# A change to a kernel

A Trainium2 kernel in raw Bass. Each change is traced through the code before it is run; then its result is given, and at the end why.

## The inputs

From the reference program:

~~~python
kernel_name = 'mk_early_fusion_d2_tok_img768_r4_1d703c'
~~~

The reference program's inputs, by name, type and shape:

~~~text
x: float32 [32, 3, 128, 128]
txt: float32 [32, 32, 192]
L0_tok_weight: float32 [192, 3, 16, 16]
L0_tok_move_bias: float32 [3]
L0_attn_Wq: float32 [192, 192]
L0_attn_bq: float32 [192]
L0_attn_Wk: float32 [192, 192]
L0_attn_bk: float32 [192]
L0_attn_Wv: float32 [192, 192]
L0_attn_bv: float32 [192]
L0_attn_Wo: float32 [192, 192]
L0_attn_bo: float32 [192]
L0_ffn_slots: float32 [64, 192]
L0_ffn_scale: float32 [64]
L0_ffn_fc1_weight: float32 [64, 192, 768]
L0_ffn_fc1_bias: float32 [64, 768]
L0_ffn_fc2_weight: float32 [64, 768, 192]
L0_ffn_fc2_bias: float32 [64, 192]
L0_ffn_norm_weight: float32 [192]
L1_attn_Wq: float32 [192, 192]
L1_attn_Wk: float32 [192, 192]
L1_attn_Wv: float32 [192, 192]
L1_ffn_Wr: float32 [192, 8]
L1_ffn_W1: float32 [8, 192, 768]
L1_ffn_b1: float32 [8, 768]
L1_ffn_W2: float32 [8, 768, 192]
L1_ffn_b2: float32 [8, 192]
~~~

## The kernel

This version passes the check below. Parts that the changes do not touch are left out, as marked.

~~~python
from contextlib import ExitStack
import numpy as np
import concourse.bass as bass
from concourse import mybir
F32 = mybir.dt.float32
BF16 = mybir.dt.bfloat16
F32R = mybir.dt.float32r
ALU = mybir.AluOpType
ACT = mybir.ActivationFunctionType
AX = mybir.AxisListType
B = 32
T_IMG, T_TXT = 64, 32
T = T_IMG + T_TXT
D = 192
HALF = D // 2
PATCH, CIN = 16, 3
KP = CIN * PATCH * PATCH
KC = KP // 128
NH, DH = 12, 16
HH = NH // 2
HPAD = 32
HG = 128 // HPAD
NG = NH // HG
# ... lines 24 to 38 stand in the diff
    eng.wait_ge(sem, b * per + per)
def reused(eng, sem, b, depth, per=1):
    if not isinstance(b, int) or b >= depth:
        eng.wait_ge(sem, b * per - (depth - 1) * per)
def steps(eng, n, stages, unroll=UNROLL, depth=UNROLL):
    last = max(lag for _, lag in stages)
    first = -(-(last + depth) // unroll) * unroll
    for t in range(first):
        for stage, lag in stages:
            if t >= lag:
                stage(t - lag, (t - lag) % unroll)
    end = n // unroll
    with eng.Fori(first // unroll, end) as j:
        for u in range(unroll):
# ... lines 53 to 63 left out
class Prog:
# ... lines 65 to 67 left out
    def phase_sem(self, name):
        s = self.nc.alloc_semaphore(name)
        self.live.append(s)
# ... lines 71 to 75 left out
def build(nc, A):
    with ExitStack() as ctx:
        g = Prog(nc)
        def sem(name):
            return ctx.enter_context(nc.semaphore(name))
        def sb(name, shape, dt=F32):
            return ctx.enter_context(nc.sbuf_tensor(name, shape, dt))
        g.ident = sb("ident", [128, 128])
        g.idx = sb("idx", [128, NTILES], mybir.dt.uint32)
# ... lines 85 to 104 stand in the diff
            def small(name, shape):
                return norms.enter_context(nc.sbuf_tensor(name, shape, F32))
            g.stats = small("stats", [T, B, 6])
            g.rstd = small("rstd", [T, B])
            g.nmr = small("nmr", [T, B])
            g.lnt = small("lnt", [T, 4, B])
# ... lines 111 to 116 stand in the diff
                    def weight(name, shape):
                        return weights.enter_context(nc.sbuf_tensor("a_" + name, shape, F32))
                    g.a0 = dict(wqk=weight("wqk", [HALF + 1, 2, 2 * D]), wv=weight("wv", [HALF + 1, 2, D]),
                                wo=weight("wo", [128, NG, D]), bo=weight("bo", [T, D]), hmask=weight("hmask", [HALF, HH]),
                                sl=weight("sl", [NS, D]), sl_scale=weight("sl_scale", [NS, 1]))
# ... lines 122 to 126 left out
            g.lg = small("t_lg", [T, B, NE])
            g.colsum = small("t_colsum", [T, NE])
# ... lines 129 to 135 left out
def layernorm_scale(eng_v, eng_s, g, s):
    st = g.stats
    mean, half_diff, var, sq = (g.lnt[:, i, :] for i in range(4))
    if eng_v is not None:
        v = eng_v
        v.tensor_tensor(mean, st[:, :, 1], st[:, :, 4], ALU.add).then_inc(s, 1)
        v.tensor_tensor(half_diff, st[:, :, 1], st[:, :, 4], ALU.subtract).then_inc(s, 1)
        v.tensor_tensor(var, st[:, :, 2], st[:, :, 5], ALU.add).then_inc(s, 1)
# ... lines 144 to 150 left out
        v.wait_ge(s, 8)
        v.scalar_tensor_tensor(g.nmr[:, :], mean, -0.5, g.rstd[:, :], ALU.mult, ALU.mult).then_inc(s, 1)
        v.wait_ge(s, 9)
# ... lines 154 to 168 stand in the diff
    sp.dma_start(w["sl_scale"][:, :], A["slot_scale"].unsqueeze(1)).then_inc(g.s_slw, 16)
    sp.dma_start(g.nw[:, :], A["norm_w"].unsqueeze(0).broadcast_to([T, D])).then_inc(g.s_slw, 16)
    sp.dma_start(w["wqk"][0:HALF, :, :], A["a0_wqk"][0:D, :].rearrange("(k p) n -> p k n", k=2)).then_inc(g.s_w0, 16)
# ... lines 172 to 175 left out
    sp.dma_start(w["bo"][:, :], A["a0_bo"].unsqueeze(0).broadcast_to([T, D])).then_inc(g.s_w0, 16)
    sp.dma_start(w["hmask"][:, :], A["head_mask"]).then_inc(g.s_w0, 16)
def embed(nc, A, g):
    NT = B * T_IMG
    CH = 512
    NCH = NT // CH
    TPC = CH // 128
    SPC = CH // T_IMG
    NRAW = 3
    with ExitStack() as ctx:
        def sem(name):
# ... lines 187 to 193 stand in the diff
        move = sb("move", [128, KC])
        keep = sb("keep", [128, KC])
        ones = sb("ones_e", [128, 128])
        sf = sb("sf", [128, D])
        s_w, s_txt = sem("e_w"), sem("e_txt")
        s_x = [sem(f"e_x{c}") for c in range(NCH)]
        s_ones, s_wsign, s_wabs, s_sfps, s_sf = (sem(n) for n in ("e_ones", "e_wsign", "e_wabs", "e_sfps", "e_sf"))
        s_sign, s_row, s_edge, s_tile, s_out, s_stats, s_ln = (
            sem(n) for n in ("e_sign", "e_row", "e_edge", "e_tile", "e_out", "e_stats", "e_ln"))
        block = ctx.enter_context(nc.Block())
        @block.sync
        def _(sp):
# ... lines 206 to 208 left out
            for c in range(NCH):
                if c >= NRAW:
                    sp.wait_ge(s_sign, KC * (c - NRAW + 1))
                sp.dma_start(x_raw[:, c % NRAW, :, :],
                             A["x_patches"][:, :, c * CH:(c + 1) * CH].rearrange("k p n -> p k n")).then_inc(s_x[c], 16)
                if c == 0:
                    sp.dma_start(g.h[T_IMG:T, :, :], A["txt"].rearrange("b t d -> t b d")).then_inc(s_txt, 16)
            sp.dma_start(g.ident[:, :], A["ident"]).then_inc(g.s_const, 16)
            load_attention0(sp, A, g)
        @block.gpsimd
        def _(pool):
            pool.memset(ones[:, :], 1.0 / KP).then_inc(s_ones, 1)
            pool.wait_ge(s_w, 48)
            for c in range(NCH):
                item(pool, s_sign, c, KC)
                tok = x_sign[:, :, c * CH:(c + 1) * CH].rearrange("p k (q j) -> p k q j", j=8)[:, :, :, 0]
                row = x_sign[0:CIN * PATCH, 0, c * CH:(c + 1) * CH].rearrange("p (b i j) -> p b i j", i=8, j=8)
                pool.tensor_scalar(row[:, :, 0, :], row[:, :, 0, :], 0.0, None, ALU.mult).then_inc(s_row, 1)
                item(pool, s_row, c)
                pool.tensor_tensor(tok, tok, keep[:, :].unsqueeze(2).broadcast_to([128, KC, CH // 8]),
                                   ALU.mult).then_inc(s_edge, 1)
        @block.scalar
        def _(act):
            act.wait_ge(s_w, 48)
            act.activation(w_sign[:, :, :], w_raw[:, :, :], ACT.Sign).then_inc(s_wsign, 1)
            act.wait_ge(s_wsign, 1)
            act.activation(w_raw[:, :, :], w_raw[:, :, :], ACT.Abs).then_inc(s_wabs, 1)
            for c in range(NCH):
                act.wait_ge(s_x[c], 16)
                for k in range(KC):
                    act.activation(x_sign[:, k, c * CH:(c + 1) * CH], x_raw[:, c % NRAW, k, :],
                                   ACT.Sign, bias=move[:, k:k + 1]).then_inc(s_sign, 1)
            layernorm_scale(None, act, g, s_ln)
# ... lines 242 to 258 left out
        def _(v):
# ... lines 260 to 263 left out
            def scale_tiles(c):
                for u in range(TPC):
                    v.wait_ge(s_tile, c * TPC + u + 1)
                    for i in range(2):
                        b = c * (2 * TPC) + 2 * u + i
                        v.tensor_tensor(g.h[0:T_IMG, bass.ds(b, 1), :],
                                        g.ps[64 * i:64 * i + 64, u, 0:D].unsqueeze(1),
                                        sf[64 * i:64 * i + 64, :].unsqueeze(1), ALU.mult).then_inc(s_out, 1)
            v.wait_ge(s_txt, 16)
            with v.Fori(0, NCH) as c:
                scale_tiles(c)
                v.wait_ge(s_out, c * SPC + (SPC + 2 * TPC))
                for i in range(SPC):
                    v.bn_stats(g.stats[:, bass.ds(c * SPC + i, 1), :].rearrange("p a s -> p (a s)"),
                               g.h[:, bass.ds(c * SPC + i, 1), :].rearrange("p a d -> p (a d)")).then_inc(s_stats, 1)
            v.wait_ge(s_stats, B)
            layernorm_scale(v, None, g, s_ln)
def attention0(nc, A, g):
    with ExitStack() as ctx:
        def sem(name):
            return g.phase_sem("a_" + name)
        def sb(name, shape, dt=F32):
            return ctx.enter_context(nc.sbuf_tensor("a_" + name, shape, dt))
# ... lines 287 to 305 left out
        s_set, s_vset, s_ones = sem("set"), sem("vset"), sem("ones")
        s_xn, s_bo, s_xTp, s_xTs, s_qkp, s_vp, s_qks, s_vs, s_kb = (
            sem(n) for n in ("xn", "bo", "xTp", "xTs", "qkp", "vp", "qks", "vs", "kb"))
        s_sc, s_mx, s_sub, s_exp, s_sum, s_rs, s_rw = (sem(n) for n in ("sc", "mx", "sub", "exp", "sum", "rs", "rw"))
        s_pTp, s_pTs, s_rTp, s_rTs, s_oTp, s_oTs, s_op, s_res, s_st, s_ln = (
            sem(n) for n in ("pTp", "pTs", "rTp", "rTs", "oTp", "oTs", "op", "res", "st", "ln"))
        s_sl, s_slroot, s_slT = (sem(n) for n in ("sl", "slroot", "slT"))
        slT_ps = g.ps[0:HALF, 7, 0:2 * NS].rearrange("p (k s) -> p k s", k=2)
# ... lines 314 to 317 left out
        scores = g.ps[0:T, 3:6, 0:HG * T].rearrange("p r (h t) -> p r h t", t=T)
        bank_pT = [g.ps[0:T, 6 + r % 2, 0:HG * T] for r in range(NG)]
        bank_rT = g.ps[:, 7, 0:NG * T].rearrange("p (r t) -> p r t", t=T)
# ... lines 321 to 328 stand in the diff
            pool.memset(vv[:, :, :, :], 0.0).then_inc(s_vset, 1)
            pool.wait_ge(s_ones, 1)
            pool.memset(xT[HALF:HALF + 1, :, 1, :], 1.0).then_inc(s_set, 1)
            pool.wait_ge(s_w, 7 * 16)
            def add_bias(b, i):
                item(pool, s_xn, b)
                hb = g.h[:, bass.ds(b, 1), :]
                pool.tensor_tensor(hb, hb, bo[:, :].unsqueeze(1), ALU.add).then_inc(s_bo, 1)
            def block_diagonal(b, i):
# ... lines 338 to 340 left out
                for hf in range(2):
                    ins = pool.tensor_tensor(
                        kb[:, k, hf, :, :], qk[:, k, 2 + hf, :].unsqueeze(1).broadcast_to([HALF, HH, T]),
                        hmask[:, :].unsqueeze(2).broadcast_to([HALF, HH, T]), ALU.mult)
                ins.then_inc(s_kb, 1)
            def widen(b, i):
# ... lines 347 to 349 left out
                pool.tensor_tensor(rw[:, k, :, :], rs[:, k, :].unsqueeze(2).broadcast_to([T, NH, HPAD]),
                                   ones[:, :].unsqueeze(2).broadcast_to([T, NH, HPAD]), ALU.mult).then_inc(s_rw, 1)
            steps(pool, B, [(add_bias, 0), (widen, 3), (block_diagonal, 1)])
        @block.scalar
        def _(act):
# ... lines 355 to 359 left out
            def x_copy(b, i):
                item(act, s_xTp, b)
                reused(act, s_vp, b, 2)
                act.activation(xT[0:HALF, i % 2, :, :],
                               bank_x[0:HALF, 0:2 * T].rearrange("p (k t) -> p k t", k=2), ACT.Copy).then_inc(s_xTs, 1)
            def qk_copy(b, i):
# ... lines 366 to 368 left out
                act.activation(qk[:, i % 2, :, :], bank_qk, ACT.Copy).then_inc(s_qks, 1)
            def v_copy(b, i):
                item(act, s_vp, b)
                reused(act, s_oTp, b, 4)
                act.activation(vv[:, i, :, 0:DH],
                               bank_x[0:T, 2 * T:2 * T + D].rearrange("p (h d) -> p h d", d=DH), ACT.Copy).then_inc(s_vs, 1)
# ... lines 375 to 377 left out
            def p_copy(b, rounds):
                for r in rounds:
                    act.wait_ge(s_pTp, b * NG + r + 1)
                    reused(act, s_oTp, b, 1)
                    act.activation(pT[:, r, :, :], bank_pT[r].rearrange("p (h t) -> p h t", t=T),
                                   ACT.Copy).then_inc(s_pTs, 1)
# ... lines 384 to 387 left out
            def r_copy(b, i):
                item(act, s_rTp, b)
                reused(act, s_oTs, b, 1)
                act.activation(rT[:, :, :], bank_rT, ACT.Copy).then_inc(s_rTs, 1)
# ... lines 392 to 395 left out
        def _(v):
# ... lines 397 to 400 left out
            def residual(b, i):
                item(v, s_op, b)
                item(v, s_bo, b)
                hb = g.h[:, bass.ds(b, 1), :]
                v.tensor_tensor(hb, bank_out.unsqueeze(1), hb, ALU.add).then_inc(s_res, 1)
                v.wait_ge(s_res, b + 1)
                v.bn_stats(g.stats[:, bass.ds(b, 1), :].rearrange("p a s -> p (a s)"),
                           hb.rearrange("p a d -> p (a d)")).then_inc(s_st, 1)
# ... lines 409 to 439 left out
        def _(pe):
# ... lines 441 to 476 left out
            def turn(b, i, r):
                for j in range(HG):
                    mm = pe.transpose(bank_pT[r][:, j * T:(j + 1) * T], p[:, i % 2, r * HG + j, :], g.ident[0:T, 0:T])
                mm.then_inc(s_pTp, 1)
# ... lines 481 to 492 left out
            def attend(b, i):
# ... lines 494 to 500 left out
                for r in range(NG):
                    mm = pe.transpose(bank_rT[:, r, :], rw[:, i % 2, r * HG:(r + 1) * HG, :].rearrange("p h w -> p (h w)"),
                                      g.ident[0:T, 0:T])
                mm.then_inc(s_rTp, 1)
                values(b, i, 2).then_inc(s_oTp, 1)
            def output(b, i):
                item(pe, s_oTs, b)
                reused(pe, s_res, b, 1)
                for r in range(NG):
                    mm = pe.matmul(bank_out, oT[:, r, :], wo[:, r, :], start=(r == 0), stop=(r == NG - 1))
                mm.then_inc(s_op, 1)
            steps(pe, B, [(project, 1), (turn_first, 3), (score, 2), (transpose_x, 0), (attend, 3), (output, 4)])
def soft_moe(nc, A, g):
# ... lines 514 to 523 stand in the diff
    NP = B // 2
    CH = 4
    NQ = B // CH
    with ExitStack() as ctx:
        def sem(name):
            return g.phase_sem("d_" + name)
        def sb(name, shape, dt=F32):
            return ctx.enter_context(nc.sbuf_tensor("d_" + name, shape, dt))
# ... lines 532 to 534 left out
        lg = sb("lg", [T, B, NS])
        dm = sb("dm", [NS, 2, CH, T])
        dT = sb("dT", [T, 2, CH, NS])
        cs = sb("cs", [T, 2, 3, CH])
        dsm = sb("dsm", [NS, 2, 3, CH])
# ... lines 540 to 545 left out
        (s_neg, s_u, s_sq, s_xTp, s_xTs, s_raw, s_ms, s_root, s_chain, s_scales, s_lg, s_lgT, s_cmx, s_csub, s_cexp,
         s_csum, s_crs, s_c, s_dmx, s_dsub, s_dexp, s_dsum, s_drs, s_d, s_dTp, s_cTp, s_dTs, s_cTs, s_yp, s_ys) = (
             sem(n) for n in ("neg", "u", "sq", "xTp", "xTs", "raw", "ms", "root", "chain", "scales", "lg", "lgT",
                              "cmx", "csub", "cexp", "csum", "crs", "c", "dmx", "dsub", "dexp", "dsum", "drs", "d",
                              "dTp", "cTp", "dTs", "cTs", "yp", "ys"))
        b_x = [g.ps[0:HALF, i, 0:4 * T].rearrange("p (b k t) -> p b k t", b=2, k=2) for i in range(2)]
# ... lines 552 to 559 stand in the diff
        def chunk(q):
            return slice(q * CH, (q + 1) * CH)
        @block.vector
        def _(v):
# ... lines 564 to 568 left out
            with v.Fori(0, B // UNROLL) as j:
                for i in range(UNROLL):
                    b = j * UNROLL + i
                    v.scalar_tensor_tensor(u[:, bass.ds(b, 1), :], g.h[:, bass.ds(b, 1), :], neg_mean[:, bass.ds(b, 1)],
                                           g.nw[:, :].unsqueeze(1), ALU.add, ALU.mult).then_inc(s_u, 1)
# ... lines 574 to 588 left out
            def logits(q, i):
# ... lines 590 to 593 left out
                v.tensor_reduce(cs[:, i, 0, :], lg[:, chunk(q), :], AX.X, ALU.max).then_inc(s_cmx, 1)
# ... lines 595 to 600 left out
            def combine_sum(q, i):
                item(v, s_cexp, q)
                v.tensor_reduce(cs[:, i, 1, :], lg[:, chunk(q), :], AX.X, ALU.add).then_inc(s_csum, 1)
# ... lines 604 to 612 left out
            def scale_turned(q, i):
                item(v, s_dTp, q)
                reused(v, s_yp, q, 2)
                v.tensor_tensor(dT[:, i, :, :], b_dT, wide(in_scale[:, chunk(q)], NS), ALU.mult).then_inc(s_dTs, 1)
# ... lines 617 to 633 left out
        def _(act):
            act.wait_ge(s_ms, 1)
            act.activation(root[:, 0, :], t_ms[:, :], ACT.Sqrt).then_inc(s_root, 1)
            def x_copy(q, i):
                item(act, s_xTp, q)
                reused(act, s_raw, q, 2)
                act.activation(xT[:, i % 2, :, :, :], b_x[i % 2], ACT.Copy).then_inc(s_xTs, 1)
            def square(q, i):
                for b in range(2):
                    act.wait_ge(s_u, q * 2 + b + 1)
                    reused(act, s_sq, q, 1, 2)
                    act.activation(junk[:, :].unsqueeze(1), u[:, bass.ds(q * 2 + b, 1), :], ACT.Square,
                                   accum_out=ss[:, bass.ds(q * 2 + b, 1)]).then_inc(s_sq, 1)
# ... lines 647 to 649 left out
            def combine_exp(q, i):
                item(act, s_csub, q)
                act.activation(lg[:, chunk(q), :], lg[:, chunk(q), :], ACT.Exp).then_inc(s_cexp, 1)
# ... lines 653 to 655 left out
            def turned_copy(q, i):
                item(act, s_cTp, q)
                act.activation(g.combT[:, chunk(q), :], b_cT, ACT.Copy).then_inc(s_cTs, 1)
            def y_copy(q, i):
                item(act, s_yp, q)
                act.activation(g.yT[:, :, :, chunk(q)].rearrange("p k s b -> p b k s"), b_y,
                               ACT.Copy).then_inc(s_ys, 1)
            few_steps(NQ, [(dispatch_exp, 1), (combine_exp, 1), (turned_copy, 2), (y_copy, 3)])
        @block.tensor
        def _(pe):
# ... lines 666 to 673 left out
            def products(q, i):
                item(pe, s_xTs, q)
                for b in range(2):
                    for k in range(2):
                        mm = pe.matmul(raw[:, q * 2 + b, :], xT[:, i % 2, b, k, :], g.slT[:, k, :], start=(k == 0), stop=(k == 1))
                mm.then_inc(s_raw, 1)
            def transpose_logits(q, i):
                item(pe, s_lg, q)
                reused(pe, s_dsub, q, 1)
                for b in range(CH):
                    mm = pe.transpose(b_lgT[:, b, :], lg[:, q * CH + b, :],
                                      g.ident[0:T, 0:T])
                mm.then_inc(s_lgT, 1)
            def transpose_weights(q, i):
                item(pe, s_d, q)
                reused(pe, s_dTs, q, 1)
                for b in range(CH):
                    mm = pe.transpose(b_dT[:, b, :], dm[:, i, b, :], g.ident[0:NS, 0:NS])
                mm.then_inc(s_dTp, 1)
# ... lines 693 to 708 stand in the diff
def slot_ffn(nc, A, g):
    with ExitStack() as ctx:
        def sem(name):
# ... lines 712 to 848 stand in the diff
        def _(act):
            layernorm_scale(None, act, g, s_ln)
def attention1(nc, A, g):
    with ExitStack() as ctx:
        def sem(name):
            return g.phase_sem("b_" + name)
        def sb(name, shape, dt=F32):
            return ctx.enter_context(nc.sbuf_tensor("b_" + name, shape, dt))
# ... lines 857 to 871 left out
        hT = sb("hT", [HALF, 2, 2, T])
        wr = sb("wr", [HALF, 2, NE])
        ones = sb("ones", [HALF, T])
        s_keep, s_hTp, s_hTs, s_gp, s_gs, s_ones, s_cs = (
            sem(n) for n in ("keep", "hTp", "hTs", "gp", "gs", "ones", "cs"))
        (s_w, s_xn, s_xTp, s_xTs, s_qk, s_v, s_vs, s_ra, s_rot, s_rTp, s_rTs, s_sc, s_msk, s_mx, s_nm, s_exp, s_rs,
         s_pTp, s_pTs, s_o, s_res, s_st, s_ln) = (sem(n) for n in (
# ... lines 879 to 887 left out
        b_hT = g.ps[0:HALF, 7, 0:2 * T].rearrange("p (k t) -> p k t", k=2)
# ... lines 889 to 891 left out
        block = ctx.enter_context(nc.Block())
        @block.sync
        def _(sp):
# ... lines 895 to 907 left out
            sp.dma_start(g.e1[HALF:HALF + 1, 1, :, :], A["moe_b1"].unsqueeze(0)).then_inc(g.s_e, 16)
# ... lines 909 to 912 left out
        def _(v):
            v.wait_ge(s_w, 6 * 16)
            def norm_input(b, i):
                reused(v, s_xTp, b, 2)
                v.tensor_scalar(xn[:, i % 2, :].unsqueeze(1), g.h[:, bass.ds(b, 1), :], g.rstd[:, bass.ds(b, 1)],
                                g.nmr[:, bass.ds(b, 1)], ALU.mult, ALU.add).then_inc(s_xn, 1)
# ... lines 919 to 939 left out
            def residual(b, i):
                item(v, s_rs, b)
                item(v, s_o, b)
                reused(v, s_hTp, b, 4)
                reused(v, s_keep, b, 4)
                v.scalar_tensor_tensor(hn[:, i, :].unsqueeze(1), b_o.unsqueeze(1), sc[:, i, 3:4], g.h[:, bass.ds(b, 1), :],
                                       ALU.mult, ALU.add).then_inc(s_res, 1)
            def statistics(b, i):
                item(v, s_res, b)
                v.bn_stats(g.stats[:, bass.ds(b, 1), :].rearrange("p a s -> p (a s)"), hn[:, i, :]).then_inc(s_st, 1)
# ... lines 950 to 959 left out
        def _(pool):
            pool.memset(ones[:, :], 1.0).then_inc(s_ones, 1)
            def keep(b, i):
                item(pool, s_res, b)
                pool.tensor_copy(g.h[:, bass.ds(b, 1), :], hn[:, i, :].unsqueeze(1)).then_inc(s_keep, 1)
            def add_parts(b, i):
                k = i % 2
                item(pool, s_ra, b)
                pool.tensor_tensor(ra[:, k, :], ra[:, k, :], rb[:, k, :], ALU.add).then_inc(s_rot, 1)
            steps(pool, B, [(keep, 5), (add_parts, 2)])
# ... lines 970 to 1058 left out
def route(nc, A, g):
    with ExitStack() as ctx:
        def sem(name):
            return g.phase_sem("r1_" + name)
        def sb(name, shape, dt=F32):
            return ctx.enter_context(nc.sbuf_tensor("r1_" + name, shape, dt))
        iota, padrow, before, tokid = g.iota, g.padrow, g.before, g.tokid
# ... lines 1066 to 1069 left out
        both = sb("both", [T, B, NE])
# ... lines 1071 to 1096 left out
        block = ctx.enter_context(nc.Block())
        @block.sync
        def _(sp):
            sp.dma_start(A["out"][0:NTOK, :].rearrange("(b t) d -> t b d", t=T), g.h[:, :, :]).then_inc(s_h, 16)
            sp.wait_ge(s_zero, 1)
            sp.dma_start(A["out"][NTOK:NTOK + 128, :], zero[:, :]).then_inc(s_tab, 16)
            sp.dma_start(A["xtab"][NTOK:NTOK + 128, :], zero[:, :]).then_inc(s_tab, 16)
            rows = A["xtab"][0:NTOK, :].rearrange("(b t) d -> t b d", t=T)
            for q in range(4):
                sp.wait_ge(s_norm, (q + 1) * B // 4)
                part = slice(q * B // 4, (q + 1) * B // 4)
                sp.dma_start(rows[:, part, :], g.h[:, part, :]).then_inc(s_tab, 16)
            sp.wait_ge(s_tab, 6 * 16)
        @block.gpsimd
        def _(pool):
            pool.memset(ones[:, :], 1.0).then_inc(s_ones, 1)
            pool.memset(zero[:, :], 0.0).then_inc(s_zero, 1)
            pool.wait_ge(s_clo, 1)
            for q in range(4):
                pool.wait_ge(s_occ, q + 1)
                occ = info[:, q, :, 0, :].bitcast(F32)
                cols = slice(PART * (q % 2), PART * (q % 2) + PART)
                pool.tensor_tensor(info[:, q, :, 1, :], occ, tokid[:, cols].unsqueeze(2).broadcast_to([T, PART, NTILES]),
                                   ALU.mult).then_inc(s_info, 1)
                pool.tensor_tensor(info[:, q, :, 3, :], occ, c_lo[:, q // 2, cols].bitcast(F32).unsqueeze(2).broadcast_to(
                    [T, PART, NTILES]), ALU.mult).then_inc(s_info, 1)
        @block.scalar
        def _(act):
            act.wait_ge(s_d, 1)
            act.activation(ex[:, :], ex[:, :], ACT.Exp).then_inc(s_ex, 1)
            act.wait_ge(s_h, 16)
            with act.Fori(0, B // UNROLL) as j:
                for i in range(UNROLL):
                    hb = g.h[:, bass.ds(j * UNROLL + i, 1), :]
                    act.activation(hb, hb, ACT.Identity, scale=g.rstd[:, bass.ds(j * UNROLL + i, 1)],
                                   bias=g.nmr[:, bass.ds(j * UNROLL + i, 1)]).then_inc(s_norm, 1)
        @block.vector
        def _(v):
# ... lines 1135 to 1148 left out
            for k in range(2):
                src = g.lg if k == 0 else lg2
# ... lines 1151 to 1189 left out
            flat = lambda x: x[:, :, :].rearrange("p k b -> p (k b)")
# ... lines 1191 to 1215 left out
        def _(pe):
            pe.wait_ge(s_both, 1)
            flat = both[:, :, :].rearrange("p b e -> p e b")
# ... lines 1219 to 1227 left out
def expert_tiles(nc, A, g):
    NCOL = NE // 4 * F
    with ExitStack() as ctx:
        def sem(name):
            return g.phase_sem("x_" + name)
        def sb(name, shape, dt=F32):
            return ctx.enter_context(nc.sbuf_tensor("x_" + name, shape, dt))
# ... lines 1235 to 1241 left out
        n1 = len(pieces)
# ... lines 1243 to 1249 left out
        hid = sb("hid", [128, F])
        h_hi = sb("h_hi", [128, FC, 128], F32R)
        h_lo = sb("h_lo", [128, FC, 128], F32R)
        b2 = sb("b2", [128, NE, D])
        ys = sb("ys", [128, 2, D])
        s_sum = sem("sum")
        s_b2, s_mem, s_one, s_hi, s_lo_v, s_lo_p, s_xTp, s_xh, s_xl, s_h1, s_r0, s_r1, s_hTp, s_hh, s_hl, s_y, s_ya, s_ys = (
            sem(n) for n in ("b2", "mem", "one", "hi", "lo_v", "lo_p", "xTp", "xh", "xl", "h1", "r0", "r1", "hTp", "hh",
                             "hl", "y", "ya", "ys"))
        N2 = F // 2
        s_x, s_add = g.s_x, g.s_add
        b_x = g.ps[0:HALF, 0, 0:256].rearrange("p (k t) -> p k t", k=2)
        b_h = [g.ps[:, 1 + n, 0:N2] for n in range(2)]
        b_hT = [g.ps[:, 3 + n, 0:3 * 128].rearrange("p (k t) -> p k t", k=3) for n in range(2)]
        b_y = [g.ps[:, 5 + i, 0:2 * D].rearrange("p (two d) -> p two d", two=2) for i in range(2)]
        block = ctx.enter_context(nc.Block())
        @block.sync
        def _(sp):
            sp.dma_start(b2[:, :, :], A["moe_b2"].unsqueeze(0).broadcast_to([128, NE, D])).then_inc(s_b2, 16)
# ... lines 1269 to 1296 left out
        def _(act):
# ... lines 1298 to 1315 left out
            def turn_copy(i, u):
                reused(act, s_y, i, 1)
                for n in range(2):
                    act.wait_ge(s_hTp, i * 2 + n + 1)
                    act.activation(h_hi[:, 3 * n:3 * n + 3, :], b_hT[n], ACT.Copy).then_inc(s_hh, 1)
                if isinstance(i, int) and i == 0:
                    split(late)
# ... lines 1323 to 1328 left out
        def _(v):
# ... lines 1330 to 1354 left out
            def add_bias(i, u):
                e = v.value_load(g.te[0:1, bass.ds(i, 1)], min_val=0, max_val=NE - 1)
                item(v, s_y, i)
                if not isinstance(i, int) or i >= 2:
                    v.wait_ge(s_add, i * 16 - 16)
                v.tensor_tensor(ys[:, u % 2, :].unsqueeze(1), b_y[u % 2][:, 0, :].unsqueeze(1), b2[:, bass.ds(e, 1), :],
                                ALU.add).then_inc(s_sum, 1)
                item(v, s_sum, i)
                v.tensor_tensor(ys[:, u % 2, :], b_y[u % 2][:, 1, :], ys[:, u % 2, :], ALU.add).then_inc(s_ya, 1)
            steps(v, NTILES, [(relu, 1), (x_rest, 0), (turn_rest, 1), (add_bias, 2)])
        @block.tensor
        def _(pe):
            pe.wait_ge(s_one, 1)
            regs = [pe.alloc_register(f"tile_expert{u}") for u in range(UNROLL)]
            def pick(i, u):
                pe.reg_load(regs[u], g.te[0:1, bass.ds(i, 1)])
# ... lines 1371 to 1381 left out
            def first(i, u):
                if isinstance(i, int) and i == 0:
                    pe.wait_ge(s_lo_v, sum(n < n1 for n in on_vector))
                    pe.wait_ge(s_lo_p, sum(n < n1 for n in on_pool))
                e = expert(u)
                item(pe, s_xl, i)
                for n in range(2):
# ... lines 1389 to 1395 left out
                    mm.then_inc(s_h1, 1)
            def turn(i, u):
                item(pe, s_r0, i)
                item(pe, s_r1, i)
                reused(pe, s_hl, i, 1, 2)
                for n in range(2):
                    for k in range(3):
                        c = 3 * n + k
                        mm = pe.transpose(b_hT[n][:, k, :], hid[:, c * 128:(c + 1) * 128], g.ident[:, :])
                    mm.then_inc(s_hTp, 1)
            def second(i, u):
# ... lines 1407 to 1419 left out
def lay_out(i):
# ... lines 1421 to 1425 left out
    xs = xs.reshape(B, CIN, n, PATCH, n, PATCH).transpose(3, 5, 1, 0, 2, 4).reshape(KC, 128, B * n * n)
    w = a["L0_tok_weight"].transpose(2, 3, 1, 0).reshape(KP, D)
    kw = (np.arange(KP) // CIN) % PATCH
    q = {
# ... lines 1430 to 1432 left out
        "tok_move": np.tile(a["L0_tok_move_bias"], KP // CIN).reshape(KC, 128).T,
        "tok_keep": (kw != 0).astype(np.float32).reshape(KC, 128).T,
        "ident": np.eye(128, dtype=np.float32),
        "head_mask": np.kron(np.eye(HH), np.ones((DH, 1))).astype(np.float32),
        "a0_wqk": np.concatenate([np.concatenate([a["L0_attn_Wq"], a["L0_attn_Wk"]], 1),
                                  np.concatenate([a["L0_attn_bq"], a["L0_attn_bk"]])[None]], 0),
        "a0_wv": np.concatenate([a["L0_attn_Wv"], a["L0_attn_bv"][None]], 0),
# ... lines 1440 to 1447 stand in the diff
    q["rope_cos"] = np.tile(np.repeat(cos, 2, axis=1), (1, 2))
    q["rope_sin"] = np.tile(sin, (1, 2))
    q["rope_nsin"] = -q["rope_sin"]
# ... lines 1451 to 1455 left out
    pad = NTOK + np.arange(128, dtype=np.float32)
# ... lines 1457 to 1460 left out
    wo[:, :DH] = a["L0_attn_Wo"].reshape(NH, DH, D)
    q["a0_wo"] = wo.reshape(NH * HPAD, D)
    return {k: np.ascontiguousarray(v) for k, v in q.items()}
def declare(nc, arrays):
    A = {k: nc.dram_tensor(f"in_{k}", v.shape, mybir.dt.from_np(v.dtype), kind="ExternalInput").ap()
         for k, v in arrays.items()}
    A["out"] = nc.dram_tensor("out_h", (NTOK + 128, D), F32, kind="ExternalOutput").ap()
    A["xtab"] = nc.dram_tensor("xtab", (NTOK + 128, D), F32, kind="Internal").ap()
# ... lines 1469 to 1477 left out
~~~

## The check

Each version is built for the chip and then run in the instruction-level simulator with its race detector on. The run must end, and the outputs must be finite and agree with the reference within bounds. A version can fail by a data race, a semaphore race, a deadlock, NaN or inf, wrong values, a read of memory that it has not written, or a refusal by the build. The simulator fills memory that was never written with NaN and refuses most reads of bytes that still belong to an earlier tile.

## Change 1, to the kernel above

~~~diff
--- before.py
+++ after.py
@@ -24,15 +24,20 @@
 NS = 64
 F = 768
 FC = F // 128
-GS = 4
+GS = 8
 NGR = NS // GS
-W1_DMAS = 3
+SC = 4
+SH = NS // 2
+KQ = D // 64
+UNIT = 2 * KQ * F
+NU = 6
+PER = 4
 NE = 8
 NTILES = 55
 NTOK = B * T
 NX = 4
 NPAIR = 2 * B
-assert NTILES >= (2 * NTOK + NE * 127) // 128 and 2 * GS == NE
+assert NTILES >= (2 * NTOK + NE * 127) // 128 and UNIT == SC * FC * D
 EPS = 1e-5
 UNROLL = 4
 def item(eng, sem, b, per=1):
@@ -85,20 +90,21 @@
         g.cw = sb("cw", [128, NTILES])
         g.te = sb("te", [128, NTILES], mybir.dt.int32)
         g.s_const = sem("s_const")
-        n1, n2, nh = 4 * GS * F, 2 * GS * FC * D, B * D
+        n1, n2 = 2 * NE * F, FC * NE * D
+        NF = NU - 1
+        assert n1 + n2 <= NF * UNIT
         held = ExitStack()
-        g.flat = held.enter_context(nc.sbuf_tensor("flat", [128, n1 + n2 + nh], F32))
+        g.flat = held.enter_context(nc.sbuf_tensor("flat", [128, NF * UNIT + B * D], F32))
         w1_flat, w2_flat = g.flat[0:HALF + 1, 0:n1], g.flat[:, n1:n1 + n2]
-        g.h = g.flat[0:T, n1 + n2:].rearrange("p (b d) -> p b d", d=D)
-        g.w1 = w1_flat.rearrange("p (i k s f) -> p i k s f", i=2, k=2, f=F)
-        g.w2 = w2_flat.rearrange("p (i s n) -> p i s n", i=2, n=FC * D)
+        g.ring = [g.flat[:, u * UNIT:(u + 1) * UNIT] for u in range(NF)]
+        g.raw = g.flat[:, (NF - 2) * UNIT:NF * UNIT]
+        g.h = g.flat[0:T, NF * UNIT:].rearrange("p (b d) -> p b d", d=D)
         g.e1 = w1_flat.rearrange("p (k e f) -> p k e f", k=2, f=F)
         g.e2 = w2_flat.rearrange("p (k e d) -> p k e d", k=FC, d=D)
         g.s_e = sem("s_e")
         g.s_x = [sem(f"s_x{i}") for i in range(NX)]
         g.s_add = sem("s_add")
-        g.s_w1 = [sem(f"s_w1_{i}") for i in range(2)]
-        g.s_w2 = [sem(f"s_w2_{i}") for i in range(2)]
+        g.s_ring = [sem(f"s_ring{i}") for i in range(NU)]
         psum = ctx.enter_context(nc.psum_tensor("psum", [128, 8, 512], F32))
         g.ps = psum
         with ExitStack() as norms:
@@ -111,6 +117,7 @@
             with ExitStack() as layer0:
                 def small0(name, shape):
                     return layer0.enter_context(nc.sbuf_tensor(name, shape, F32))
+                g.ring.append(small0("ring_last", [128, UNIT])[:, :])
                 g.nw = small0("nw", [T, D])
                 g.slT = small0("slT", [HALF, 2, NS])
                 with ExitStack() as weights:
@@ -154,15 +161,10 @@
     if eng_s is not None:
         eng_s.wait_ge(s, 6)
         eng_s.activation(sq, var, ACT.Sqrt).then_inc(s, 1)
-def load_slots(sp, A, g, gr, i, w1_free=lambda: None, w2_free=lambda: None):
-    src = A["fc1_w"][bass.ds(gr * GS, GS), :, :].rearrange("s (k p) n -> k p s n", k=2)
-    w1_free()
-    for k in range(2):
-        sp.dma_start(g.w1[0:HALF, i, k, :, :], src[k]).then_inc(g.s_w1[i], 16)
-    sp.dma_start(g.w1[HALF:HALF + 1, i, 1, :, :], A["fc1_b"][bass.ds(gr * GS, GS), :].unsqueeze(0)).then_inc(g.s_w1[i], 16)
-    w2_free()
-    sp.dma_start(g.w2[:, i, :, :], A["fc2_w"][bass.ds(gr * GS, GS), :, :].rearrange(
-        "s (p k) n -> p s (k n)", k=FC)).then_inc(g.s_w2[i], 16)
+def load_unit(sp, A, g, u):
+    gr, part = u // PER, u % PER
+    src = A["slot_w1"][2 * gr + part] if part < 2 else A["slot_w2"][2 * gr + part - 2]
+    sp.dma_start(g.ring[u % NU], src).then_inc(g.s_ring[u % NU], 16)
 def load_attention0(sp, A, g):
     w = g.a0
     sp.dma_start(w["sl"][:, :], A["slots"]).then_inc(g.s_slw, 16)
@@ -187,7 +189,7 @@
             return g.phase_sem(name)
         def sb(name, shape, dt=F32):
             return ctx.enter_context(nc.sbuf_tensor(name, shape, dt))
-        x_raw = sb("x_raw", [128, NRAW, KC, CH])
+        x_raw = g.raw.rearrange("p (i k n) -> p i k n", i=NRAW, k=KC)
         x_sign = sb("x_sign", [128, KC, NT], BF16)
         w_raw = sb("w_raw", [128, KC, D])
         w_sign = sb("w_sign", [128, KC, D], BF16)
@@ -321,8 +323,8 @@
         block = ctx.enter_context(nc.Block())
         @block.sync
         def _(sp):
-            for gr in range(2):
-                load_slots(sp, A, g, gr, gr)
+            for u in range(NU):
+                load_unit(sp, A, g, u)
         @block.gpsimd
         def _(pool):
             pool.memset(ones[:, :], 1.0).then_inc(s_ones, 1)
@@ -514,10 +516,10 @@
     with ExitStack() as ctx:
         def sb(name, shape, dt=F32):
             return ctx.enter_context(nc.sbuf_tensor("m_" + name, shape, dt))
-        g.yT = sb("yT", [HALF, 2, NS, B])
-        g.combT = sb("combT", [NS, B, T])
+        g.yT = sb("yT", [128, KQ, SH, B])
+        g.combT = sb("combT", [128, B, T])
         dispatch(nc, A, g)
-        g.y2 = sb("y2", [NS, B, D])
+        g.y2 = sb("y2", [128, B, D])
         slot_ffn(nc, A, g)
         combine(nc, A, g)
 def dispatch(nc, A, g):
@@ -552,8 +554,8 @@
         raw = g.ps[0:T, 4:8, :].rearrange("p n (b s) -> p (n b) s", s=NS)
         b_lgT = g.ps[0:NS, 0, 0:CH * T].rearrange("p (b t) -> p b t", b=CH)
         b_dT = g.ps[0:T, 1, 0:CH * NS].rearrange("p (b s) -> p b s", b=CH)
-        b_cT = g.ps[0:NS, 2, 0:CH * T].rearrange("p (b t) -> p b t", b=CH)
-        b_y = g.ps[0:HALF, 3, 0:2 * CH * NS].rearrange("p (b k s) -> p b k s", b=CH, k=2)
+        b_cT = g.ps[:, 2, 0:CH * T].rearrange("p (b t) -> p b t", b=CH)
+        b_y = g.ps[:, 3, 0:CH * KQ * SH].rearrange("p (b k s) -> p b k s", b=CH, k=KQ)
         block = ctx.enter_context(nc.Block())
         def wide(small, n):
             return small.unsqueeze(2).broadcast_to([small.shape[0], small.shape[1], n])
@@ -693,16 +695,19 @@
                 item(pe, s_c, q)
                 reused(pe, s_cTs, q, 1)
                 for b in range(CH):
-                    mm = pe.transpose(b_cT[:, b, :], lg[:, q * CH + b, :],
-                                      g.ident[0:T, 0:T])
+                    for r in range(2):
+                        mm = pe.matmul(b_cT[64 * r:64 * r + 64, b, :], lg[:, q * CH + b, :], g.ident[0:T, 0:T],
+                                       start=True, stop=True, tile_position=(0, 64 * r))
                 mm.then_inc(s_cTp, 1)
             def gather(q, i):
                 item(pe, s_dTs, q)
                 reused(pe, s_ys, q, 1)
                 for b in range(CH):
-                    for k in range(2):
-                        mm = pe.matmul(b_y[:, b, k, :], u[:, q * CH + b, k * HALF:(k + 1) * HALF], dT[:, i, b, :],
-                                       start=True, stop=True)
+                    for k in range(KQ):
+                        for r in range(2):
+                            mm = pe.matmul(b_y[64 * r:64 * r + 64, b, k, :], u[:, q * CH + b, 64 * k:64 * k + 64],
+                                           dT[:, i, b, SH * r:SH * (r + 1)], start=True, stop=True,
+                                           tile_position=(0, 64 * r))
                 mm.then_inc(s_yp, 1)
             few_steps(NP, [(transpose_x, 0), (products, 1)])
             few_steps(NQ, [(transpose_logits, 0), (transpose_weights, 2), (gather, 3)])
@@ -712,137 +717,158 @@
             return g.phase_sem("f_" + name)
         def sb(name, shape, dt=F32):
             return ctx.enter_context(nc.sbuf_tensor("f_" + name, shape, dt))
-        yg = sb("yg", [HALF + 1, 2, 2, GS, B])
+        NCK = 2 * FC
+        N2 = F // 2
         hid = sb("hid", [128, 2, F])
-        hT = sb("hT", [128, 2, FC, 128])
-        b2 = sb("b2", [128, NGR, D])
-        y2g = sb("y2g", [128, 2, D])
-        s_b2, s_one, s_yg, s_h1, s_gelu, s_hTp, s_hTs, s_y2p, s_y2s = (
-            sem(n) for n in ("b2", "one", "yg", "h1", "gelu", "hTp", "hTs", "y2p", "y2s"))
+        hT = sb("hT", [128, 2, NCK, 128])
+        b1 = sb("b1", [128, NGR, NCK, SC])
+        y2g = sb("y2g", [128, 2, 2, D])
+        s_b1, s_b2, s_h1, s_hid_a, s_hid_v, s_hTp, s_hb, s_gelu, s_y2p, s_y2s = (
+            sem(n) for n in ("b1", "b2", "h1", "hid_a", "hid_v", "hTp", "hb", "gelu", "y2p", "y2s"))
         s_y2 = [sem(f"y2_{i}") for i in range(2)]
-        N2 = F // 2
+        b_h = [[g.ps[:, 2 * n + r, 0:N2] for r in range(2)] for n in range(2)]
+        b_hT = [g.ps[:, 4 + q, :] for q in range(3)]
+        b_y = [g.ps[:, 7, r * D:(r + 1) * D] for r in range(2)]
         block = ctx.enter_context(nc.Block())
         @block.sync
         def _(sp):
-            bias = A["fc2_b"].rearrange("(g s) d -> s g d", s=GS)
-            for s in range(GS):
-                sp.dma_start(b2[B * s:B * (s + 1), :, :], bias[s].unsqueeze(0).broadcast_to([B, NGR, D])).then_inc(s_b2, 16)
-            with sp.Fori(1, NGR // 2) as j:
-                for u in range(2):
-                    load_slots(sp, A, g, j * 2 + u, u, lambda: sp.wait_ge(s_h1, j * 2 + (u - 1)),
-                               lambda: sp.wait_ge(s_y2p, j * 2 + (u - 1)))
-        @block.gpsimd
-        def _(pool):
-            pool.memset(yg[HALF:HALF + 1, :, 1, :, :], 1.0).then_inc(s_one, 1)
-            def pick(gr, i):
-                reused(pool, s_h1, gr, 2)
-                pool.tensor_copy(yg[0:HALF, i, :, :, :], g.yT[:, :, bass.ds(gr * GS, GS), :]).then_inc(s_yg, 1)
-            steps(pool, NGR, [(pick, 0)], unroll=2, depth=2)
+            sp.dma_start(b1[:, :, :, :], A["slot_b1"].rearrange("p (g k c) -> p g k c", g=NGR, k=NCK)).then_inc(s_b1, 16)
+            for u in range(NU, NGR * PER):
+                gr, part = (u - NU) // PER, (u - NU) % PER
+                if part < 2:
+                    sp.wait_ge(s_h1, 2 * gr + 2)
+                else:
+                    sp.wait_ge(s_y2p, 2 * gr + part - 1)
+                load_unit(sp, A, g, u)
+                if u == NU:
+                    sp.dma_start(g.y2[NS:2 * NS, :, :], A["fc2_b"].unsqueeze(1).broadcast_to([NS, B, D])).then_inc(s_b2, 16)
+            sp.wait_ge(s_b2, 16)
         @block.scalar
         def _(act):
-            def gelu(gr, i):
-                reused(act, s_hTp, gr, 2, 2)
+            def evacuate(gr):
                 for n in range(2):
-                    act.wait_ge(s_h1, gr + 1)
-                    act.activation(hid[:, i, n * N2:(n + 1) * N2], g.ps[:, n, 0:N2], ACT.Gelu).then_inc(s_gelu, 1)
-            def put(gr, i):
-                item(act, s_y2s, gr)
-                act.dma_start(g.y2[gr * GS:(gr + 1) * GS, :, :], y2g[:, i, :]).then_inc(s_y2[i], 16)
-            for t in range(NGR + 1):
-                if t < NGR:
-                    gelu(t, t % 2)
-                if t >= 1:
-                    put(t - 1, (t - 1) % 2)
+                    act.wait_ge(s_h1, 2 * gr + n + 1)
+                    if gr >= 1:
+                        act.wait_ge(s_hTp, 3 * gr)
+                    act.activation(hid[:, 0, n * N2:(n + 1) * N2], b_h[n][0], ACT.Copy).then_inc(s_hid_a, 1)
+            def gelu(gr):
+                for q in range(3):
+                    act.wait_ge(s_hb, 3 * gr + q + 1)
+                    piece = hT[:, gr % 2, 4 * q:4 * q + 4, :]
+                    act.activation(piece, piece, ACT.Gelu).then_inc(s_gelu, 1)
+            def put(gr):
+                for r in range(2):
+                    act.wait_ge(s_y2s, 2 * gr + r + 1)
+                    s0 = SH * r + SC * gr
+                    act.dma_start(g.y2[s0:s0 + SC, :, :], y2g[:, gr % 2, r, :]).then_inc(s_y2[gr % 2], 16)
+            evacuate(0)
+            for gr in range(NGR):
+                gelu(gr)
+                if gr + 1 < NGR:
+                    evacuate(gr + 1)
+                put(gr)
             for i in range(2):
-                act.wait_ge(s_y2[i], 16 * NGR // 2)
+                act.wait_ge(s_y2[i], 32 * NGR // 2)
         @block.vector
         def _(v):
-            v.wait_ge(s_b2, 16 * GS)
-            def turn_copy(gr, i):
-                reused(v, s_y2p, gr, 2)
+            def evacuate(gr):
                 for n in range(2):
-                    v.wait_ge(s_hTp, gr * 2 + n + 1)
-                    v.tensor_copy(hT[:, i, 3 * n:3 * n + 3, :], g.ps[:, 2 + n, 0:384].rearrange("p (k m) -> p k m", k=3)).then_inc(s_hTs, 1)
-            def add_bias(gr, i):
-                item(v, s_y2p, gr)
-                if not isinstance(gr, int):
-                    v.wait_ge(s_y2[i], (gr - i) * 8)
-                elif gr >= 2:
-                    v.wait_ge(s_y2[i], 16 * (gr // 2))
-                v.tensor_tensor(y2g[:, i, :].unsqueeze(1), g.ps[:, 4, 0:D].unsqueeze(1),
-                                b2[:, bass.ds(gr, 1), :], ALU.add).then_inc(s_y2s, 1)
-            steps(v, NGR, [(turn_copy, 1), (add_bias, 1)], unroll=2, depth=2)
+                    v.wait_ge(s_h1, 2 * gr + n + 1)
+                    if gr >= 1:
+                        v.wait_ge(s_hTp, 3 * gr)
+                    v.tensor_copy(hid[:, 1, n * N2:(n + 1) * N2], b_h[n][1]).then_inc(s_hid_v, 1)
+            def add_bias(gr):
+                for q in range(3):
+                    v.wait_ge(s_hTp, 3 * gr + q + 1)
+                    if gr >= 2:
+                        v.wait_ge(s_y2p, 2 * (gr - 1))
+                    v.tensor_tensor(hT[:, gr % 2, 4 * q:4 * q + 4, :].rearrange("p k (c b) -> p k c b", c=SC),
+                                    b_hT[q].rearrange("p (k c b) -> p k c b", k=4, c=SC),
+                                    b1[:, gr, 4 * q:4 * q + 4, :].unsqueeze(3).broadcast_to([128, 4, SC, B]),
+                                    ALU.add).then_inc(s_hb, 1)
+            def y_copy(gr):
+                for r in range(2):
+                    v.wait_ge(s_y2p, 2 * gr + r + 1)
+                    if gr >= 2:
+                        v.wait_ge(s_y2[gr % 2], 32 * (gr // 2))
+                    v.tensor_copy(y2g[:, gr % 2, r, :], b_y[r]).then_inc(s_y2s, 1)
+            v.wait_ge(s_b1, 16)
+            evacuate(0)
+            for gr in range(NGR):
+                add_bias(gr)
+                if gr + 1 < NGR:
+                    evacuate(gr + 1)
+                y_copy(gr)
         @block.tensor
         def _(pe):
-            pe.wait_ge(s_one, 1)
-            def loaded(sems, gr, i, dmas):
-                if isinstance(gr, int):
-                    pe.wait_ge(sems[i], 16 * dmas * (gr // 2 + 1))
-                else:
-                    pe.wait_ge(sems[i], (gr - i) * (8 * dmas) + 16 * dmas)
-            def first(gr, i):
-                item(pe, s_yg, gr)
-                loaded(g.s_w1, gr, i, W1_DMAS)
-                reused(pe, s_gelu, gr, 1, 2)
+            def landed(u):
+                pe.wait_ge(g.s_ring[u % NU], 16 * (u // NU + 1))
+            def first(gr):
+                landed(PER * gr)
+                landed(PER * gr + 1)
+                w1 = [g.ring[(PER * gr + i) % NU].rearrange("p (c k f) -> p c k f", c=2, k=KQ) for i in range(2)]
+                if gr >= 1:
+                    pe.wait_ge(s_hid_a, 2 * gr)
+                    pe.wait_ge(s_hid_v, 2 * gr)
                 for n in range(2):
-                    for k in range(2):
-                        rows = HALF + k
-                        for s in range(GS):
-                            mm = pe.matmul(g.ps[B * s:B * (s + 1), n, 0:N2], yg[0:rows, i, k, s, :],
-                                           g.w1[0:rows, i, k, s, n * N2:(n + 1) * N2],
-                                           start=(k == 0), stop=(k == 1), tile_position=(0, B * s))
-                mm.then_inc(s_h1, 1)
-            def turn(gr, i):
-                item(pe, s_gelu, gr, 2)
-                for n in range(2):
-                    if not isinstance(gr, int) or gr >= 1:
-                        pe.wait_ge(s_hTs, gr * 2 + n - 1)
-                    for k in range(3):
-                        mm = pe.transpose(g.ps[:, 2 + n, 128 * k:128 * (k + 1)], hid[:, i, 3 * n + k:F:FC], g.ident[:, :])
+                    for k in range(KQ):
+                        for c in range(SC):
+                            for r in range(2):
+                                rows = slice(64 * r, 64 * r + 64)
+                                mm = pe.matmul(b_h[n][r][B * c:B * (c + 1), :], g.yT[rows, k, SC * gr + c, :],
+                                               w1[c // 2][rows, c % 2, k, n * N2:(n + 1) * N2],
+                                               start=(k == 0), stop=(k == KQ - 1), tile_position=(64 * r, B * c))
+                    mm.then_inc(s_h1, 1)
+            def turn(gr):
+                pe.wait_ge(s_hid_a, 2 * gr + 2)
+                pe.wait_ge(s_hid_v, 2 * gr + 2)
+                for q in range(3):
+                    if gr >= 1:
+                        pe.wait_ge(s_hb, 3 * (gr - 1) + q + 1)
+                    for m in range(4):
+                        r, k = (4 * q + m) // FC, (4 * q + m) % FC
+                        mm = pe.transpose(b_hT[q][:, 128 * m:128 * (m + 1)], hid[:, r, 128 * k:128 * (k + 1)], g.ident[:, :])
                     mm.then_inc(s_hTp, 1)
-            def second(gr, i):
-                item(pe, s_hTs, gr, 2)
-                loaded(g.s_w2, gr, i, 1)
-                reused(pe, s_y2s, gr, 1)
-                for k in range(FC):
-                    for s in range(GS):
-                        mm = pe.matmul(g.ps[B * s:B * (s + 1), 4, 0:D], hT[:, i, k, B * s:B * (s + 1)],
-                                       g.w2[:, i, s, k * D:(k + 1) * D], start=(k == 0), stop=(k == FC - 1),
-                                       tile_position=(0, B * s))
-                mm.then_inc(s_y2p, 1)
-            steps(pe, NGR, [(turn, 1), (first, 0), (second, 1)], unroll=2, depth=2)
+            def second(gr):
+                for r in range(2):
+                    landed(PER * gr + 2 + r)
+                    pe.wait_ge(s_gelu, 3 * gr + 2 + r)
+                    if gr >= 1:
+                        pe.wait_ge(s_y2s, 2 * gr)
+                    w2 = g.ring[(PER * gr + 2 + r) % NU].rearrange("p (c k d) -> p c k d", c=SC, k=FC)
+                    for k in range(FC):
+                        for c in range(SC):
+                            mm = pe.matmul(b_y[r][B * c:B * (c + 1), :], hT[:, gr % 2, FC * r + k, B * c:B * (c + 1)],
+                                           w2[:, c, k, :], start=(k == 0), stop=(k == FC - 1), tile_position=(0, B * c))
+                    mm.then_inc(s_y2p, 1)
+            first(0)
+            for gr in range(NGR):
+                turn(gr)
+                if gr + 1 < NGR:
+                    first(gr + 1)
+                second(gr)
 def combine(nc, A, g):
+    NB = 8
     with ExitStack() as ctx:
         def sem(name):
             return g.phase_sem("c_" + name)
-        cT = ctx.enter_context(nc.sbuf_tensor("c_cT", [NS, UNROLL, T], F32))
-        s_cT, s_mm, s_res, s_st, s_ln = (sem(n) for n in ("cT", "mm", "res", "st", "ln"))
+        s_mm, s_res, s_st, s_ln = (sem(n) for n in ("mm", "res", "st", "ln"))
         block = ctx.enter_context(nc.Block())
-        @block.gpsimd
-        def _(pool):
-            def pick(b, i):
-                reused(pool, s_mm, b, 4)
-                pool.tensor_copy(cT[:, i, :].unsqueeze(1), g.combT[:, bass.ds(b, 1), :]).then_inc(s_cT, 1)
-            steps(pool, B, [(pick, 0)])
         @block.tensor
         def _(pe):
-            def mix(b, i):
-                item(pe, s_cT, b)
-                reused(pe, s_res, b, 4)
-                pe.matmul(g.ps[0:T, i, 0:D], cT[:, i, :], g.y2[:, bass.ds(b, 1), :].rearrange("p a d -> p (a d)"),
-                          start=True, stop=True).then_inc(s_mm, 1)
-            steps(pe, B, [(mix, 0)])
+            for b in range(B):
+                if b >= NB:
+                    pe.wait_ge(s_res, b - NB + 1)
+                pe.matmul(g.ps[0:T, b % NB, 0:D], g.combT[:, b, :], g.y2[:, b, :], start=True, stop=True).then_inc(s_mm, 1)
         @block.vector
         def _(v):
-            def residual(b, i):
-                item(v, s_mm, b)
-                hb = g.h[:, bass.ds(b, 1), :]
-                v.tensor_tensor(hb, g.ps[0:T, i, 0:D].unsqueeze(1), hb, ALU.add).then_inc(s_res, 1)
-            def statistics(b, i):
-                item(v, s_res, b)
-                v.bn_stats(g.stats[:, bass.ds(b, 1), :].rearrange("p a s -> p (a s)"),
-                           g.h[:, bass.ds(b, 1), :].rearrange("p a d -> p (a d)")).then_inc(s_st, 1)
-            steps(v, B, [(residual, 0), (statistics, 1)])
+            for b in range(B + 1):
+                if b < B:
+                    v.wait_ge(s_mm, b + 1)
+                    v.tensor_tensor(g.h[:, b, :], g.ps[0:T, b % NB, 0:D], g.h[:, b, :], ALU.add).then_inc(s_res, 1)
+                if b >= 1:
+                    v.wait_ge(s_res, b)
+                    v.bn_stats(g.stats[:, b - 1, :], g.h[:, b - 1, :]).then_inc(s_st, 1)
             v.wait_ge(s_st, B)
             layernorm_scale(v, None, g, s_ln)
         @block.scalar
@@ -1440,8 +1466,12 @@
         "a0_bo": a["L0_attn_bo"],
     }
     q.update({"norm_w": a["L0_ffn_norm_weight"], "slots": a["L0_ffn_slots"], "slot_scale": a["L0_ffn_scale"],
-              "fc1_w": a["L0_ffn_fc1_weight"], "fc1_b": a["L0_ffn_fc1_bias"],
-              "fc2_w": a["L0_ffn_fc2_weight"], "fc2_b": a["L0_ffn_fc2_bias"]})
+              "fc2_b": a["L0_ffn_fc2_bias"]})
+    w1 = a["L0_ffn_fc1_weight"].reshape(2, NGR, 2, 2, KQ, 64, F)
+    q["slot_w1"] = w1.transpose(1, 2, 0, 5, 3, 4, 6).reshape(2 * NGR, 128, UNIT)
+    w2 = a["L0_ffn_fc2_weight"].reshape(2, NGR, SC, FC, 128, D)
+    q["slot_w2"] = w2.transpose(1, 0, 4, 2, 3, 5).reshape(2 * NGR, 128, UNIT)
+    q["slot_b1"] = a["L0_ffn_fc1_bias"].reshape(2, NGR, SC, FC, 128).transpose(4, 1, 0, 3, 2).reshape(128, NS * FC)
     theta = np.float32(10000.0) ** (-2.0 * np.arange(D // 2, dtype=np.float32) / np.float32(D))
     angle = np.arange(T, dtype=np.float32)[:, None] * theta[None, :].astype(np.float32)
     cos, sin = np.cos(angle).astype(np.float32), np.sin(angle).astype(np.float32)
~~~

### Trace

1. Diff in order.
 - Constants: GS=8, so NGR=8. SC=4, SH=32, KQ=3, UNIT=2·3·768=4608, NU=6, PER=4.
 - build: `g.flat` becomes five units plus h. `g.ring`, `g.raw` and `g.s_ring` are new, and `ring_last` lives in layer0.
 - `load_slots` becomes `load_unit`.
 - embed: `x_raw` becomes a view of `g.raw`.
 - attention0: sync loads units 0..5.
 - soft_moe: `yT`, `combT` and `y2` take 128 partitions.
 - dispatch: `b_cT` (bank 2) and `b_y` (bank 3) cover 128 partitions and are filled by matmuls at column tiles 0 and 64.
 - slot_ffn is rewritten. It uses banks 0-3 (`b_h`), 4-6 (`b_hT`) and 7 (`b_y`), with new semaphores.
 - combine is rewritten: no pool stage, eight banks.
 - lay_out: `slot_w1`, `slot_w2` and `slot_b1` are new.

2. Shapes and space. The assert wants UNIT = SC·FC·D = 4·6·192 = 4608, which holds. n1+n2 = 12288+9216 = 21504 ≤ 23040 holds. `x_raw` needs 3·6·512 = 9216 = 2·UNIT, which is the size of `g.raw`. Per partition, flat grows from 110592 to 116736 bytes and `ring_last` adds 18432. embed loses the 36864-byte `x_raw`. slot_ffn's own tensors shrink from 28160 to 23040 bytes and `yT` by 4096. Only attention0 gains the full 24576, and its tensor list is left out. The printed shapes suggest about 211 KB in all, in slot_ffn, below the usable 208 KiB. No refusal is visible there.

3. Does aliasing `x_raw` with units 3 and 4 race? Those units are first loaded in attention0's sync block, after embed's block. `g.h` starts at 5·UNIT, past `g.raw`. The phases already reuse freed SBUF across blocks, so nothing new opens here.

4. Weight layout. `slot_w1` ends as (gr, part, r, p, c, k, F), so partition 64r+p holds d = 64k+p of slot 32r+4gr+2·part+c. `first` reads `w1[c // 2][rows, c % 2, k, ...]` against `g.yT[rows, k, SC * gr + c, :]`. `gather` writes yT with `u[..., 64k:64k+64]` and `dT[..., SH*r:SH*(r+1)]`. The slots agree. `slot_w2` ends as (gr, r, p, c, k, d), with unit 2gr+r and f = 128k+p. `slot_b1` ends as p, gr, (r k), c, matching `b1[128, NGR, NCK, SC]`. All agree.

5. dispatch. `b_cT` receives lg.T times identity, [64,96], at partitions 0 and 64; each matmul has start and stop, so nothing accumulates. `b_y` holds 4·3·32 = 384 columns, inside one bank. The copies to `combT` and `yT` cover all 128 partitions, so every later read there has a writer.

6. Ring waits. u=6 reuses slot 0 (unit 0, gr 0, part 0) and waits `s_h1` ≥ 2, the end of `first(0)`. u=8 replaces unit 2 and waits `s_y2p` ≥ 1; u=9 waits for 2. Middle trip u=16 replaces unit 10 (gr 2, part 2) and waits `s_y2p` ≥ 5, the end of second(2), r=0. Last u=31 replaces unit 25 (gr 6, part 1) and waits `s_h1` ≥ 14. `landed(u)` wants 16·(u//6+1), one DMA per increment of 16, and the next load of a slot starts only after its reader passed. No mixed counts.

7. Can the loop lock? PE runs first(0), then turn(g), first(g+1), second(g). first(2) needs units 8 and 9, released by second(0), which is earlier. first(3) needs 12 and 13, released by second(1), also earlier. DVE's evacuate(1) needs `s_h1` and `s_hTp` ≥ 3, both given before second(0). ACT's put(0) needs `s_y2s`, from y_copy(0). The closing wait 32·8//2 = 128 equals four groups of 32 per parity. The chain terminates.

8. hid and hT. evacuate(gr) waits `s_hTp` ≥ 3gr, so the former transposes have finished. add_bias(gr≥2) waits `s_y2p` ≥ 2(gr-1), so second(gr-2) has finished with that half of hT. second r=0 uses chunks 0..5 and waits two gelu pieces; r=1 uses 6..11 and waits three. Both are covered.

9. PSUM in `first`. Row tiles r=0 and r=1 write different banks, 2n and 2n+1, as the Trainium skill's PSUM page demands of row tiles. The four c groups open at once lie in different quadrants, so their first_mm clears do not meet. ACT reads bank 2n and DVE bank 2n+1 only after `s_h1` counts n, while PE moves to the other pair. In `turn`, each q has its own bank and waits `s_hb`. Clean.

10. PSUM in `second`. `b_y = [g.ps[:, 7, r * D:(r + 1) * D] for r in range(2)]` puts both halves into bank 7, columns 0:192 and 192:384, over all four quadrants. Is the accumulation safe? r=0 ends before r=1 starts, and clearing bits leaves data alone, so the values are fine.

11. Is the evacuation ordered against the other half? For gr=0, PE finishes r=0 and raises `s_y2p` to 1. DVE's `v.wait_ge(s_y2p, 2 * gr + r + 1)` is met at 1, and `v.tensor_copy(y2g[:, gr % 2, r, :], b_y[r])` reads bank 7. Meanwhile PE enters r=1, waiting on `landed(3)`, `s_gelu` ≥ 3 and, for gr≥1, `s_y2s` ≥ 2·gr. The last of these covers only the preceding group's copies; nothing waits for `s_y2s` ≥ 2gr+1. So 24 fp32 matmuls write bank 7 while DVE reads the same bank and quadrants.

12. Could another wait separate them by accident? The gelu pieces for r=1 come from ACT and the load from sync; neither depends on the copy of r=0. DVE has already passed evacuate(gr+1), since first(gr+1) precedes second(gr) on PE, so it sits ready at the wait. The overlap is therefore expected in each of the eight groups. The Trainium skill's PSUM page says a TensorE write and a VectorE read in one bank × quadrant collide even at disjoint columns, and that guarding must be by bank, not address.

13. combine. Bank b%8 is rewritten after `s_res` ≥ b-7. `y2` rows 0..63 come from put, and rows 64..127 from the `fc2_b` DMA awaited by `s_b2`. With both copies of combT, the product adds the bias correctly. Banks are separate per item. No fault.

14. Weighing: layouts, counts and the ring hold. The one fault is bank 7, where DVE's copy of the r=0 half is unordered with PE's r=1 matmuls. It should be met in the first group of slot_ffn and reported as a PSUM bank conflict. The remaining doubt is whether the detector judges disjoint columns of one bank as a conflict. Forecast: a data race.

Verdict before the run: it fails with a data race (chance of passing: 24 in 100).

### Result

The version failed with a data race.

~~~text
PsumBankConflict: PSUM bank conflict (core 0): DVE READ(psum) and the earlier PE WRITE(psum) both use PSUM bank 7, partitions 0-31, and nothing orders them: the earlier instruction is PE instruction #2169 and engine DVE is only synchronized with PE instructions through #2156.
Prior Instruction I-4112 :  PE Matmult out=[dt.float32@psum_set+3776:[[4096, 32], [1, 192]]] in=[dt.float32@flat_set+14400:[[29184, 128], [1, 192]], dt.float32@f_hT_set+1152:[[3072, 128], [1, 32]]] start_tensor_calc=False stop_tensor_calc=False tile_size=(128, 32) tile_position=(0, 0) 
Current Instruction I-3815 : DVE TensorCopy wait:S[f_y2p]>=1 out=[dt.float32@f_y2g_set:[[768, 128], [1, 192]]] in=[dt.float32@psum_set+3584:[[4096, 128], [1, 192]]]  update:S[f_y2s]++1
~~~

## Trying a fix

Step 11 found this fault: I-3815 is the first group's `y_copy` read of bank 7's r=0 half, released by `f_y2p>=1`; I-4112 writes column 192, the r=1 half. A repair must keep the read behind both halves, since no bank remains free.

~~~diff
--- before.py
+++ after.py
@@ -789,5 +789,5 @@
             def y_copy(gr):
                 for r in range(2):
-                    v.wait_ge(s_y2p, 2 * gr + r + 1)
+                    v.wait_ge(s_y2p, 2 * gr + 2)
                     if gr >= 2:
                         v.wait_ge(s_y2[gr % 2], 32 * (gr // 2))
~~~

Both copies now wait for 2·gr+2, the end of the group's r=1 matmuls; the next writes to bank 7 already wait for `s_y2s` at 2·(gr+1). No cycle appears: r=1 needs its load, gelu(gr) and earlier copies, none of which follows y_copy(gr). Counts and space stay unchanged. The remaining risk is a fault in later groups or in combine that this stop hid. Chance of passing: 85 in 100.

The patched version passed the check.

The run confirms that ordering both copies after r=1 cures the conflict; the patched version was not run on a chip. It gives up overlapping r=0's copy and `put` with r=1. "A repair must keep the read behind both halves" is false: `second` could instead wait for `s_y2s` ≥ 2·gr+1 before r=1. "writes column 192" names only the first column: I-4112 writes columns 192 to 383.

## Why change 1 failed

The rule that decides the case is on the Trainium skill's PSUM page: two engines are kept apart by bank × quadrant, not by address. The kernel before the change had one accumulation per group and quadrant in bank 4, read after its end and guarded by `reused(pe, s_y2s, gr, 1)`.

On a chip, overlapping accesses would do harm: that page reports `PSUM_COLLISION` and wrong data for disjoint columns too.

The trace in hindsight. The forecast was right. Step 11 decided it, on the layout from step 10. The message settles step 14's doubt: disjoint columns of one bank count as a conflict.

Step 11's "nothing waits for `s_y2s` ≥ 2gr+1" is false as worded: ACT's `put` waits for exactly that at r=0. No PE wait asks for it before r=1 of that group, so the finding stands. Step 12's "DVE has already passed evacuate(gr+1), since first(gr+1) precedes second(gr)" is false: PE's `second` does not wait for DVE's `evacuate(gr + 1)`, and for gr=7 there is none; the overlap is only unordered.

Step 2's room for attention0 rested on left-out lists, and step 3 leaned on earlier phases' reuse; the patched version keeps both layouts and passed.

To carry over. When a change packs two accumulations into the same quadrants of one PSUM bank and evacuates each as it finishes, check that the matmuls of the second wait for the copy of the first, or that the copy waits for both. Disjoint columns in the same quadrants do not separate TensorE's writes from VectorE's read.
